# A change to a kernel

A Trainium2 kernel in Tile for eight cores. Each change is traced through the code before it is run; then its result is given, and at the end why.

## The inputs

From the reference program:

~~~python
kernel_name = 'mk_adaln_d1_jaxref_r8_f73b33'
~~~

The reference program's inputs, by name, type and shape, before any split over the cores:

~~~text
L0_attn_x: bfloat16 [16, 256, 256]
L0_attn_g_norm: bfloat16 [256]
L0_attn_Wq: bfloat16 [256, 2048]
L0_attn_Wkv: bfloat16 [256, 256]
L0_attn_Wout: bfloat16 [2048, 256]
L0_attn_g_out: bfloat16 [256]
L0_ffn_W_up: bfloat16 [256, 256]
L0_ffn_W_down: bfloat16 [256, 256]
L0_ffn_W_gate: bfloat16 [8, 256]
L0_ffn_W_expert: bfloat16 [256, 256]
L0_c: bfloat16 [16, 256]
L0_wmod: bfloat16 [256, 1536]
~~~

## The kernel

This version passes the check below.

~~~python
import concourse.bass as bass
import concourse.tile as tile
from concourse import mybir
from concourse.masks import make_identity
from concourse.libnrt import PhysicalAddress, logical_to_physical_core_id
from concourse.replica_groups import get_dma_mask_from_physical
F32 = mybir.dt.float32
BF = mybir.dt.bfloat16
AF = mybir.ActivationFunctionType
OP = mybir.AluOpType
H = 16
EPS = 1e-5
def input_shard_spec():
    m = ("core_a", "core_b", "hbm")
    return {"L0_attn_x": (m, None, None), "L0_c": (m, None)}
def kernel(tc, ins, outs):
    nc = tc.nc
    out = outs[0]
    x = ins["L0_attn_x"]
    c = ins["L0_c"]
    wmod = ins["L0_wmod"]
    g_norm = ins["L0_attn_g_norm"]
    g_out = ins["L0_attn_g_out"]
    Wq = ins["L0_attn_Wq"]
    Wkv = ins["L0_attn_Wkv"]
    Wout = ins["L0_attn_Wout"]
    Wup = ins["L0_ffn_W_up"]
    Wdn = ins["L0_ffn_W_down"]
    Wg = ins["L0_ffn_W_gate"]
    We = ins["L0_ffn_W_expert"]
    V, S, G, T = nc.vector, nc.scalar, nc.gpsimd, nc.tensor
    from contextlib import ExitStack
    PEONLY = {mybir.EngineType.PE}
    with ExitStack() as es:
        es.enter_context(nc.allow_low_precision("bf16 operands with fp32 accumulation"))
        cp = es.enter_context(tc.tile_pool(name="consts", bufs=1))
        wk = es.enter_context(tc.tile_pool(name="work", bufs=2))
        ps_s = es.enter_context(tc.psum_pool(name="ps_s", bufs=3))
        ps_o = es.enter_context(tc.psum_pool(name="ps_o", bufs=2))
        ps_a = es.enter_context(tc.psum_pool(name="ps_a", bufs=2))
        ps_w = es.enter_context(tc.psum_pool(name="ps_w", bufs=1))
        x_sb = cp.tile([128, 4, 256], BF, name="x_sb")
        xr = x.rearrange("b (p t) d -> p b t d", p=128)
        cT = cp.tile([128, 2, 2], BF, name="cT")
        wm = cp.tile([128, 2, 1536], BF, name="wm")
        wmr = wmod.rearrange("(k p) n -> p k n", p=128)
        gn = cp.tile([128, 2], BF, name="gn")
        wq = cp.tile([128, 2, 2048], BF, name="wq")
        wqr = Wq.rearrange("(k p) n -> p k n", p=128)
        wkv = cp.tile([128, 2, 256], BF, name="wkv")
        wo = cp.tile([128, H, 256], BF, name="wo")
        wup = cp.tile([128, 2, 256], BF, name="wup")
        wdn = cp.tile([128, 2, 256], BF, name="wdn")
        we = cp.tile([128, 2, 256], BF, name="we")
        wg = cp.tile([8, 256], BF, name="wg")
        go1 = cp.tile([1, 256], BF, name="go1")
        gob = cp.tile([128, 256], BF, name="gob")
        D = nc.sync
        for k in range(2):
            D.dma_start(out=cT[:, k, :], in_=c[:, k * 128 : (k + 1) * 128].rearrange("b p -> p b"))
        S.dma_start(out=wm[:, :, 0:512], in_=wmr[:, :, 0:512])
        S.preload_act_table_set("natural_log_exp_and_others")
        D.dma_start(out=x_sb[:, 0:2, :], in_=xr[:, 0])
        D.dma_start(out=x_sb[:, 2:4, :], in_=xr[:, 1])
        G.dma_start(out=go1[:], in_=g_out[:].unsqueeze(0))
        G.dma_start(out=gn[:], in_=g_norm.rearrange("(k p) -> p k", p=128))
        D.dma_start(out=wkv[:], in_=Wkv.rearrange("(k p) n -> p k n", p=128))
        D.dma_start(out=wq[:, :, 0:1024], in_=wqr[:, :, 0:1024])
        D.dma_start(out=wm[:, :, 512:1536], in_=wmr[:, :, 512:1536])
        D.dma_start(out=wq[:, :, 1024:2048], in_=wqr[:, :, 1024:2048])
        D.dma_start(out=wup[:], in_=Wup.rearrange("(k p) n -> p k n", p=128))
        D.dma_start(out=wdn[:], in_=Wdn.rearrange("(k p) n -> p k n", p=128))
        D.dma_start(out=we[:], in_=We.rearrange("(k p) n -> p k n", p=128))
        D.dma_start(out=wg[:], in_=Wg[:, :])
        D.dma_start(out=wo[:], in_=Wout.rearrange("(h p) n -> p h n", p=128))
        ones = cp.tile([128, 128], BF, name="ones")
        V.memset(ones[:], 1.0)
        ident = cp.tile([128, 128], BF, name="ident")
        make_identity(nc, ident[:])
        G.partition_broadcast(gob[:], go1[:], channels=128)
        eps_t = cp.tile([128, 1], F32, name="eps_t")
        V.memset(eps_t[:], EPS)
        epsq_t = cp.tile([128, 1], F32, name="epsq_t")
        V.memset(epsq_t[:], 1e-12 / 256.0)
        epsk_t = cp.tile([128, 1], F32, name="epsk_t")
        V.memset(epsk_t[:], 1e-12)
        v_sb = cp.tile([128, 4, 129], BF, name="v_sb")
        V.memset(v_sb[:, :, 128:129], 1.0)
        ec = cp.tile([128, 4], F32, name="ec")
        S.activation(ec[:], cT[:].rearrange("p k b -> p (k b)"), AF.Exp, scale=-1.0)
        V.tensor_scalar(ec[:], ec[:], 1.0, None, OP.add)
        rc = cp.tile([128, 4], F32, name="rc")
        V.reciprocal(rc[:], ec[:])
        sf = cp.tile([128, 4], F32, name="sf")
        V.tensor_mul(sf[:], cT[:].rearrange("p k b -> p (k b)"), rc[:])
        sTb = cp.tile([128, 2, 4, 128], BF, name="sTb")
        for b in range(2):
            V.tensor_copy(sTb[:, 0, b::2, :], sf[:, b::2].unsqueeze(2).to_broadcast([128, 2, 128]))
        def mod_bcast(pool, tag, lo, n, b, parts):
            p = pool.tile([128, 512], F32, name="pm", tag=tag)
            for u in range(parts):
                for k in range(2):
                    T.matmul(p[:, 0:n], lhsT=sTb[:, u, k * 2 + b, :], rhs=wm[:, k, lo : lo + n], start=(u == 0 and k == 0), stop=(u == parts - 1 and k == 1))
            return p
        warm = ps_s.tile([128, 512], F32, name="warm", tag="s")
        for i in range(60):
            T.matmul(warm[:, 0:128], lhsT=ones[:], rhs=ones[:], start=True, stop=True)
        pmod = [mod_bcast(ps_o, "o", 0, 512, b, 1) for b in range(2)]
        def rstd_of(var_ap, n, name):
            l = wk.tile([128, n], F32, name=name + "l", tag=name + "l")
            S.activation(l[:], var_ap, AF.Ln, bias=eps_t[:])
            r = wk.tile([128, n], F32, name=name + "r", tag=name + "r")
            S.activation(r[:], l[:], AF.Exp, scale=-0.5)
            return r
        def stats(src_list, name):
            n = len(src_list)
            mv = wk.tile([128, n, 2], F32, name=name + "mv", tag=name + "mv")
            for i, s in enumerate(src_list):
                st = wk.tile([128, 6], F32, name=name + "st", tag=name + "st", bufs=4)
                V.bn_stats(st[:], s)
                V.bn_aggr(mv[:, i, :], st[:])
            return mv, rstd_of(mv[:, :, 1], n, name)
        xnT = cp.tile([128, 2, 512], BF, name="xnT")
        kT = cp.tile([128, 4, 128], BF, name="kT")
        qs = cp.tile([128, 2, H, 256], BF, name="qs")
        qh = cp.tile([128, 2, H, 256], BF, name="qh")
        gnf = cp.tile([128, 2], F32, name="gnf")
        zt = {}
        def ln1(b):
            ts = [2 * b, 2 * b + 1]
            mv, rs = stats([x_sb[:, t, :] for t in ts], "ln1")
            for i, t in enumerate(ts):
                z = wk.tile([128, 256], F32, name="z", tag="z", bufs=4)
                V.tensor_scalar(z[:], x_sb[:, t, :], mv[:, i, 0:1], rs[:, i : i + 1], OP.subtract, OP.mult)
                zt[t] = z
        def front_v(b):
            ts = [2 * b, 2 * b + 1]
            hs = []
            for i, t in enumerate(ts):
                t1 = wk.tile([128, 256], F32, name="t1", tag="t1", bufs=4)
                V.scalar_tensor_tensor(t1[:], pmod[b][:, 256:512], 1.0, zt[t][:], OP.add, OP.mult)
                h1 = wk.tile([128, 256], F32, name="h1", tag="h1", bufs=4)
                V.tensor_add(h1[:], pmod[b][:, 0:256], t1[:])
                hs.append(h1)
            mv2, rs2 = stats([h[:] for h in hs], "ln2")
            xns = []
            for i, t in enumerate(ts):
                xn = wk.tile([128, 256], BF, name="xn", tag="xn", bufs=4)
                V.tensor_scalar(xn[:], hs[i][:], mv2[:, i, 0:1], rs2[:, i : i + 1], OP.subtract, OP.mult)
                xns.append(xn)
            return xns
        def front_t(b, xns):
            pt = ps_a.tile([128, 2, 256], BF, name="pt", tag="a")
            for i in range(2):
                for k in range(2):
                    T.transpose(pt[:, k, i * 128 : (i + 1) * 128], xns[i][:, k * 128 : (k + 1) * 128], ident[:])
            S.activation(xnT[:, 0, b * 256 : (b + 1) * 256], pt[:, 0, :], AF.Copy, scale=gnf[:, 0:1])
            V.tensor_scalar(xnT[:, 1, b * 256 : (b + 1) * 256], pt[:, 1, :], gnf[:, 1:2], None, OP.mult)
        khs = {}
        def kv_proj(b):
            p = ps_o.tile([128, 2, 256], F32, name="pkv", tag="o")
            kss = wk.tile([128, 2], F32, name="kss", tag="kss")
            for i in range(2):
                t = 2 * b + i
                for k in range(2):
                    T.matmul(p[:, i, :], lhsT=xnT[:, k, t * 128 : (t + 1) * 128], rhs=wkv[:, k, :], start=(k == 0), stop=(k == 1))
                junk = wk.tile([128, 128], BF, name="junk", tag="junk")
                S.activation(junk[:], p[:, i, 0:128], AF.Square, accum_out=kss[:, i : i + 1])
            V.tensor_copy(v_sb[:, 2 * b : 2 * b + 2, 0:128], p[:, :, 128:256])
            kl = wk.tile([128, 2], F32, name="kl", tag="kl")
            S.activation(kl[:], kss[:], AF.Ln, bias=epsk_t[:])
            kr = wk.tile([128, 2], F32, name="kr", tag="kr")
            S.activation(kr[:], kl[:], AF.Exp, scale=-0.5)
            for i in range(2):
                kh = wk.tile([128, 128], BF, name="kh", tag="kh")
                V.tensor_scalar(kh[:], p[:, i, 0:128], kr[:, i : i + 1], None, OP.mult)
                khs[2 * b + i] = kh
        def k_tr(b):
            ptk = ps_o.tile([128, 2, 128], BF, name="ptk", tag="o")
            for i in range(2):
                T.transpose(ptk[:, i, :], khs[2 * b + i][:], ident[:])
            V.tensor_copy(kT[:, 2 * b : 2 * b + 2, :], ptk[:])
        q2s = {}
        def qproj(b, p_):
            p = ps_a.tile([128, 2, 256], F32, name="pq", tag="a")
            for i in range(2):
                h = 2 * p_ + i
                for k in range(2):
                    T.matmul(p[:, i, :], lhsT=wq[:, k, h * 128 : (h + 1) * 128], rhs=xnT[:, k, b * 256 : (b + 1) * 256], start=(k == 0), stop=(k == 1))
            S.copy(qs[:, b, 2 * p_ : 2 * p_ + 2, :], p[:])
            q2 = wk.tile([128, 2, 256], BF, name="q2", tag="q2", bufs=8)
            V.tensor_mul(q2[:], qs[:, b, 2 * p_ : 2 * p_ + 2, :], qs[:, b, 2 * p_ : 2 * p_ + 2, :])
            q2s[b, p_] = q2
        def qnorm(b, g):
            pn = ps_a.tile([128, 2, 256], F32, name="pn", tag="a")
            for j in range(4):
                T.matmul(pn[32 * j : 32 * j + 32, :, :], lhsT=ones[:, 0:32], rhs=q2s[b, g * 4 + j][:], start=True, stop=True, tile_position=(0, 32 * j))
            ln_n = wk.tile([128, 2, 256], F32, name="ln_n", tag="ln_n")
            S.activation(ln_n[:], pn[:], AF.Ln, bias=epsq_t[:])
            rn = wk.tile([128, 2, 256], BF, name="rn", tag="rn")
            S.activation(rn[:], ln_n[:], AF.Exp, scale=-0.5)
            for j in range(4):
                rnb = wk.tile([128, 2, 256], BF, name="rnb", tag="rnb", bufs=4)
                G.partition_broadcast(rnb[:], rn[32 * j : 32 * j + 1, :, :], channels=128)
                hsl = slice(g * 8 + 2 * j, g * 8 + 2 * j + 2)
                V.tensor_mul(qh[:, b, hsl, :], qs[:, b, hsl, :], rnb[:])
        gate = cp.tile([128, 2, 2, 256], F32, name="gate")
        gag = cp.tile([128, 2, 256], F32, name="gag")
        fm = cp.tile([128, 4, 2], F32, name="fm")
        sT = cp.tile([128, 4], BF, name="sT")
        wupT = cp.tile([128, 2, 256], BF, name="wupT")
        wdnR = cp.tile([128, 2, 256], BF, name="wdnR")
        wdnT = cp.tile([128, 2, 2, 256], BF, name="wdnT")
        weg = cp.tile([128, 2, 2, 264], BF, name="weg")
        def late_lo():
            V.tensor_sub(sTb[:, 1], sf[:].unsqueeze(2).to_broadcast([128, 4, 128]), sTb[:, 0])
            V.tensor_copy(sT[:], sf[:])
        def late_gate(b, i):
            p = mod_bcast(ps_s, "s", (512, 1280)[i], 256, b, 2)
            ab = wk.tile([128, 256], F32, name="ab", tag="ab")
            S.activation(ab[:], p[:, 0:256], AF.Abs)
            G.tensor_scalar(ab[:], ab[:], 0.25, None, OP.max)
            sg = wk.tile([128, 256], F32, name="sg", tag="sg")
            V.tensor_scalar(sg[:], p[:, 0:256], 0.0, 2.0, OP.is_ge, OP.mult)
            G.tensor_scalar(sg[:], sg[:], -1.0, None, OP.add)
            G.tensor_mul(gate[:, i, b, :], sg[:], ab[:])
            if i == 0:
                G.tensor_mul(gag[:, b, :], gate[:, 0, b, :], gob[:])
        def late_rest():
            pf = ps_s.tile([128, 4, 2], F32, name="pf", tag="s")
            for j in range(4):
                for k in range(2):
                    T.matmul(pf[:, j, :], lhsT=wm[:, k, 768 + j * 128 : 896 + j * 128], rhs=sT[:, 2 * k : 2 * k + 2], start=(k == 0), stop=(k == 1))
            V.tensor_copy(fm[:, 0:2, :], pf[:, 0:2, :])
            V.tensor_scalar(fm[:, 2:4, :], pf[:, 2:4, :], 1.0, None, OP.add)
            for src, dst in ((wup, wupT), (wdn, wdnR)):
                pw = ps_s.tile([128, 2, 256], BF, name="pw", tag="s")
                for dk in range(2):
                    for ok in range(2):
                        T.transpose(pw[:, dk, ok * 128 : (ok + 1) * 128], src[:, ok, dk * 128 : (dk + 1) * 128], ident[:])
                S.copy(dst[:], pw[:])
            pg = ps_s.tile([128, 2, 8], BF, name="pg", tag="s")
            for k in range(2):
                T.transpose(pg[:, k, :], wg[:, k * 128 : (k + 1) * 128], ident[0:8, 0:8])
            for b in range(2):
                V.tensor_copy(weg[:, b, :, 256:264], pg[:])
                for k in range(2):
                    G.tensor_mul(wdnT[:, b, k, :], wdnR[:, k, :], gate[:, 1, b, :])
                    G.tensor_mul(weg[:, b, k, 0:256], we[:, k, :], gate[:, 1, b, :])
        mine = cp.tile([128, 4, 256], BF, name="mine")
        every = cp.tile([128, 8, 4, 256], BF, name="every")
        rden = cp.tile([128, 32, 2], F32, name="rden")
        ov = out.rearrange("(r b) (p t) d -> p r b t d", b=2, p=128)
        units = [(b, t, p) for b in range(2) for t in range(2) for p in range(8)]
        As, os_, pts, oTs, pws = {}, {}, {}, {}, {}
        def sim(u):
            b, t, p = units[u]
            ps = ps_s.tile([128, 2, 2, 128], F32, name="ps", tag="s")
            A = wk.tile([128, 2, 2, 128], BF, name="A", tag="A", bufs=3)
            for kc in range(2):
                T.matmul(ps[:, kc, :, :], lhsT=kT[:, b * 2 + kc, :], rhs=qh[:, b, 2 * p : 2 * p + 2, t * 128 : (t + 1) * 128], start=True, stop=True)
            S.activation(A[:], ps[:], AF.Exp, scale=16.0)
            As[u] = A
        def av(u):
            b, t, p = units[u]
            po = ps_o.tile([128, 2, 256], F32, name="po", tag="o")
            for i in range(2):
                for kc in range(2):
                    T.matmul(po[:, i, 0:129], lhsT=As[u][:, kc, i, :], rhs=v_sb[:, b * 2 + kc, :], start=(kc == 0), stop=(kc == 1))
            V.reciprocal(rden[:, u, :], po[:, :, 128])
            o = wk.tile([128, 2, 128], BF, name="o", tag="o", bufs=4)
            V.tensor_mul(o[:], po[:, :, 0:128], rden[:, u, :].unsqueeze(2).to_broadcast([128, 2, 128]))
            os_[u] = o
        def otr(u):
            if u % 2 == 0:
                pts[u // 2] = ps_a.tile([128, 4, 128], BF, name="po2", tag="a")
            pt = pts[u // 2]
            for i in range(2):
                T.transpose(pt[:, (u % 2) * 2 + i, :], os_[u][:, i, :], ident[:])
            if u % 2 == 1:
                oT = wk.tile([128, 4, 128], BF, name="oT", tag="oT", bufs=4)
                S.copy(oT[:], pt[:])
                oTs[u // 2] = oT
        def wout(u2):
            b, t, p = units[2 * u2]
            if p == 0:
                pws[2 * b + t] = ps_w.tile([128, 256], F32, name="pwo", tag="w")
            pw = pws[2 * b + t]
            for i in range(4):
                h = 2 * p + i
                T.matmul(pw[:], lhsT=oTs[u2][:, i, :], rhs=wo[:, h, :], start=(h == 0), stop=(h == H - 1))
        st_ = {}
        def ffn_ln(t):
            b = t // 2
            pw = pws[t]
            mv, rs = stats([pw[:]], "ln3")
            t2 = wk.tile([128, 256], F32, name="t2", tag="t2")
            V.scalar_tensor_tensor(t2[:], pw[:], mv[:, 0, 0:1], gag[:, b, :], OP.subtract, OP.mult)
            x1 = wk.tile([128, 256], F32, name="x1", tag="x1", bufs=4)
            V.scalar_tensor_tensor(x1[:], t2[:], rs[:], x_sb[:, t, :], OP.mult, OP.add)
            mv, rs = stats([x1[:]], "ln4")
            y = wk.tile([128, 256], BF, name="y", tag="y")
            V.tensor_scalar(y[:], x1[:], mv[:, 0, 0:1], rs[:], OP.subtract, OP.mult)
            st_[t] = (x1, y)
        def ffn_tr(t):
            b = t // 2
            x1, y = st_[t]
            pt = ps_a.tile([128, 2, 128], BF, name="pt2", tag="a")
            for k in range(2):
                T.transpose(pt[:, k, :], y[:, k * 128 : (k + 1) * 128], ident[:])
            hT = wk.tile([128, 2, 128], BF, name="hT", tag="hT")
            S.activation(hT[:, 0, :], pt[:, 0, :], AF.Identity, scale=fm[:, 2, b : b + 1], bias=fm[:, 0, b : b + 1])
            V.tensor_scalar(hT[:, 1, :], pt[:, 1, :], fm[:, 3, b : b + 1], fm[:, 1, b : b + 1], OP.mult, OP.add)
            st_[t] = (x1, hT)
        def ffn_up(t):
            b = t // 2
            x1, hT = st_[t]
            pu = ps_a.tile([128, 2, 128], F32, name="pu", tag="a")
            for ok in range(2):
                for k in range(2):
                    T.matmul(pu[:, ok, :], lhsT=wupT[:, k, ok * 128 : (ok + 1) * 128], rhs=hT[:, k, :], start=(k == 0), stop=(k == 1))
            uT = wk.tile([128, 2, 128], BF, name="uT", tag="uT")
            S.activation(uT[:], pu[:], AF.Relu)
            pe = ps_a.tile([128, 264], F32, name="pe", tag="a")
            for k in range(2):
                T.matmul(pe[:], lhsT=hT[:, k, :], rhs=weg[:, b, k, :], start=(k == 0), stop=(k == 1))
            m8 = wk.tile([128, 8], F32, name="m8", tag="m8")
            V.max(m8[:], pe[:, 256:264])
            nm = wk.tile([128, 1], F32, name="nm", tag="nm")
            V.tensor_scalar(nm[:], m8[:, 0:1], -1.0, None, OP.mult)
            e2 = wk.tile([128, 2], F32, name="e2", tag="e2")
            es_ = wk.tile([128, 1], F32, name="es_", tag="es_")
            S.activation(e2[:], m8[:, 0:2], AF.Exp, bias=nm[:], accum_out=es_[:])
            er = wk.tile([128, 1], F32, name="er", tag="er")
            V.reciprocal(er[:], es_[:])
            sw = wk.tile([128, 1], F32, name="sw", tag="sw")
            V.tensor_mul(sw[:], es_[:], er[:])
            t3 = wk.tile([128, 256], F32, name="t3", tag="t3")
            V.scalar_tensor_tensor(t3[:], pe[:, 0:256], sw[:], x1[:], OP.mult, OP.add)
            st_[t] = (t3, uT)
        def ffn_dn(t):
            b = t // 2
            t3, uT = st_[t]
            pdn = ps_a.tile([128, 256], F32, name="pdn", tag="a")
            for ok in range(2):
                T.matmul(pdn[:], lhsT=uT[:, ok, :], rhs=wdnT[:, b, ok, :], start=(ok == 0), stop=(ok == 1))
            V.tensor_add(mine[:, t, :], pdn[:], t3[:])
        def send(cc):
            for arm in tc.SwitchCoreId([mybir.EngineType.Pool, mybir.EngineType.SP], n=128):
                r = arm.logical % 8
                dst = logical_to_physical_core_id(arm.logical - r, arm.node_id_4)
                pa = PhysicalAddress.from_phys(dst, node_id=arm.node_id_4)
                mask = get_dma_mask_from_physical(int(arm) % 128, dst)
                for t in range(4):
                    if r != 0:
                        cc.remote_dma(every[:, r, t, :], mine[:, t, :], remote_sem=cc.sems[t], pid=pa.pnc, routing_id=pa.rid, dma_engine_mask=mask)
                    else:
                        nc.sync.dma_start(out=ov[:, 0, t // 2, t % 2], in_=mine[:, t, :])
                        if t == 0:
                            cc.wait_entry_barrier(synchronizes=[every[:]])
                        n = 0
                        for q in range(1, 8):
                            src = logical_to_physical_core_id(arm.logical + q, arm.node_id_4)
                            n += bin(get_dma_mask_from_physical(src, int(arm) % 128)).count("1")
                        cc.wait_inc(cc.sems[t], n, acquire=[every[:, :, t, :]])
                        nc.sync.dma_start(out=ov[:, 1:8, t // 2, t % 2], in_=every[:, 1:8, t, :])
        with tc.collective(replica_groups=[list(range(8))], shared_outs=[every[:]], sems=4) as cc:
            ln1(0)
            xn0 = front_v(0)
            V.tensor_copy(gnf[:], gn[:])
            front_t(0, xn0)
            with tc.manual_schedule(engines=PEONLY):
                qproj(0, 0)
                kv_proj(0)
                qproj(0, 1)
                qproj(0, 2)
                k_tr(0)
                ln1(1)
                xn1 = front_v(1)
                late_lo()
                qproj(0, 3)
                qproj(0, 4)
                qnorm(0, 0)
                late_gate(0, 0)
                qproj(0, 5)
                front_t(1, xn1)
                late_gate(0, 1)
                qproj(0, 6)
                kv_proj(1)
                qproj(0, 7)
                k_tr(1)
                late_gate(1, 0)
                late_gate(1, 1)
                qnorm(0, 1)
                late_rest()
                n = 32
                for s in range(n + 16):
                    if s < n:
                        sim(s)
                    if s < 8:
                        qproj(1, s)
                    if s == 4:
                        qnorm(1, 0)
                    if s == 8:
                        qnorm(1, 1)
                    if 0 <= s - 1 < n:
                        av(s - 1)
                    if 0 <= s - 2 < n:
                        otr(s - 2)
                    u = s - 4
                    if 0 <= u < n and u % 2 == 1:
                        wout(u // 2)
                    for t in range(4):
                        e = s - (8 * t + 11)
                        if e == 0:
                            ffn_ln(t)
                        if e == 4:
                            ffn_tr(t)
                        if e == 5:
                            ffn_up(t)
                        if e == 6:
                            ffn_dn(t)
            send(cc)
~~~

## The check

Each version is built for the chip and then run in the instruction-level simulator with its race detector on. The run must end, and the outputs must be finite and agree with the reference within bounds. A version can fail by a data race, a semaphore race, a deadlock, NaN or inf, wrong values, a read of memory that it has not written, or a refusal by the build. The simulator fills memory that was never written with NaN and refuses most reads of bytes that still belong to an earlier tile. Tile gives a tile its slot at its first write; tiles of one tag take their slots in the order in which the code first writes them, while other ready work may be reordered; a deadlock over slots is found when the kernel is built.

## Change 1, to the kernel above

~~~diff
--- before.py
+++ after.py
@@ -2,6 +2,7 @@
 import concourse.tile as tile
 from concourse import mybir
 from concourse.masks import make_identity
+from concourse.library_config import all_libraries
 from concourse.libnrt import PhysicalAddress, logical_to_physical_core_id
 from concourse.replica_groups import get_dma_mask_from_physical
 F32 = mybir.dt.float32
@@ -31,6 +32,7 @@
     V, S, G, T = nc.vector, nc.scalar, nc.gpsimd, nc.tensor
     from contextlib import ExitStack
     PEONLY = {mybir.EngineType.PE}
+    FRONT = {mybir.EngineType.PE, mybir.EngineType.DVE, mybir.EngineType.Activation}
     with ExitStack() as es:
         es.enter_context(nc.allow_low_precision("bf16 operands with fp32 accumulation"))
         cp = es.enter_context(tc.tile_pool(name="consts", bufs=1))
@@ -56,18 +58,18 @@
         go1 = cp.tile([1, 256], BF, name="go1")
         gob = cp.tile([128, 256], BF, name="gob")
         D = nc.sync
-        for k in range(2):
-            D.dma_start(out=cT[:, k, :], in_=c[:, k * 128 : (k + 1) * 128].rearrange("b p -> p b"))
+        D.dma_start(out=cT[:, 0, :], in_=c[:, 0:128].rearrange("b p -> p b"))
+        S.dma_start(out=cT[:, 1, :], in_=c[:, 128:256].rearrange("b p -> p b"))
+        D.dma_start(out=x_sb[:, 0:2, :], in_=xr[:, 0])
         S.dma_start(out=wm[:, :, 0:512], in_=wmr[:, :, 0:512])
         S.preload_act_table_set("natural_log_exp_and_others")
-        D.dma_start(out=x_sb[:, 0:2, :], in_=xr[:, 0])
         D.dma_start(out=x_sb[:, 2:4, :], in_=xr[:, 1])
+        D.dma_start(out=wm[:, :, 512:1536], in_=wmr[:, :, 512:1536])
+        D.dma_start(out=wkv[:], in_=Wkv.rearrange("(k p) n -> p k n", p=128))
+        D.dma_start(out=gn[:], in_=g_norm.rearrange("(k p) -> p k", p=128))
+        D.dma_start(out=wq[:, :, 0:1024], in_=wqr[:, :, 0:1024])
+        D.dma_start(out=wq[:, :, 1024:2048], in_=wqr[:, :, 1024:2048])
         G.dma_start(out=go1[:], in_=g_out[:].unsqueeze(0))
-        G.dma_start(out=gn[:], in_=g_norm.rearrange("(k p) -> p k", p=128))
-        D.dma_start(out=wkv[:], in_=Wkv.rearrange("(k p) n -> p k n", p=128))
-        D.dma_start(out=wq[:, :, 0:1024], in_=wqr[:, :, 0:1024])
-        D.dma_start(out=wm[:, :, 512:1536], in_=wmr[:, :, 512:1536])
-        D.dma_start(out=wq[:, :, 1024:2048], in_=wqr[:, :, 1024:2048])
         D.dma_start(out=wup[:], in_=Wup.rearrange("(k p) n -> p k n", p=128))
         D.dma_start(out=wdn[:], in_=Wdn.rearrange("(k p) n -> p k n", p=128))
         D.dma_start(out=we[:], in_=We.rearrange("(k p) n -> p k n", p=128))
@@ -77,6 +79,7 @@
         V.memset(ones[:], 1.0)
         ident = cp.tile([128, 128], BF, name="ident")
         make_identity(nc, ident[:])
+        G.load_library(all_libraries[10])
         G.partition_broadcast(gob[:], go1[:], channels=128)
         eps_t = cp.tile([128, 1], F32, name="eps_t")
         V.memset(eps_t[:], EPS)
@@ -84,28 +87,33 @@
         V.memset(epsq_t[:], 1e-12 / 256.0)
         epsk_t = cp.tile([128, 1], F32, name="epsk_t")
         V.memset(epsk_t[:], 1e-12)
+        zero_t = cp.tile([128, 1], F32, name="zero_t")
+        V.memset(zero_t[:], 0.0)
         v_sb = cp.tile([128, 4, 129], BF, name="v_sb")
         V.memset(v_sb[:, :, 128:129], 1.0)
         ec = cp.tile([128, 4], F32, name="ec")
-        S.activation(ec[:], cT[:].rearrange("p k b -> p (k b)"), AF.Exp, scale=-1.0)
-        V.tensor_scalar(ec[:], ec[:], 1.0, None, OP.add)
         rc = cp.tile([128, 4], F32, name="rc")
-        V.reciprocal(rc[:], ec[:])
         sf = cp.tile([128, 4], F32, name="sf")
-        V.tensor_mul(sf[:], cT[:].rearrange("p k b -> p (k b)"), rc[:])
         sTb = cp.tile([128, 2, 4, 128], BF, name="sTb")
-        for b in range(2):
-            V.tensor_copy(sTb[:, 0, b::2, :], sf[:, b::2].unsqueeze(2).to_broadcast([128, 2, 128]))
+        sT = cp.tile([128, 4], BF, name="sT")
+        def silu():
+            cf = cT[:].rearrange("p k b -> p (k b)")
+            S.activation(ec[:], cf, AF.Exp, scale=-1.0)
+            V.tensor_scalar(ec[:], ec[:], 1.0, None, OP.add)
+            V.reciprocal(rc[:], ec[:])
+            V.tensor_mul(sf[:], cf, rc[:])
+            V.tensor_copy(sTb[:, 0, 0::2, :], sf[:, 0::2].unsqueeze(2).to_broadcast([128, 2, 128]))
+            S.copy(sTb[:, 0, 1::2, :], sf[:, 1::2].unsqueeze(2).to_broadcast([128, 2, 128]))
+        def silu_lo():
+            for i in range(4):
+                S.activation(sTb[:, 1, i, :], sTb[:, 0, i, :], AF.Identity, scale=-1.0, bias=sf[:, i : i + 1])
         def mod_bcast(pool, tag, lo, n, b, parts):
             p = pool.tile([128, 512], F32, name="pm", tag=tag)
             for u in range(parts):
                 for k in range(2):
                     T.matmul(p[:, 0:n], lhsT=sTb[:, u, k * 2 + b, :], rhs=wm[:, k, lo : lo + n], start=(u == 0 and k == 0), stop=(u == parts - 1 and k == 1))
             return p
-        warm = ps_s.tile([128, 512], F32, name="warm", tag="s")
-        for i in range(60):
-            T.matmul(warm[:, 0:128], lhsT=ones[:], rhs=ones[:], start=True, stop=True)
-        pmod = [mod_bcast(ps_o, "o", 0, 512, b, 1) for b in range(2)]
+        pmod = {}
         def rstd_of(var_ap, n, name):
             l = wk.tile([128, n], F32, name=name + "l", tag=name + "l")
             S.activation(l[:], var_ap, AF.Ln, bias=eps_t[:])
@@ -126,27 +134,54 @@
         qh = cp.tile([128, 2, H, 256], BF, name="qh")
         gnf = cp.tile([128, 2], F32, name="gnf")
         zt = {}
-        def ln1(b):
+        def ln1_stats(b):
             ts = [2 * b, 2 * b + 1]
-            mv, rs = stats([x_sb[:, t, :] for t in ts], "ln1")
+            mv = wk.tile([128, 2, 2], F32, name="mv1", tag="mv1")
             for i, t in enumerate(ts):
+                st = wk.tile([128, 6], F32, name="st1", tag="st1", bufs=4)
+                V.bn_stats(st[:], x_sb[:, t, :])
+                V.bn_aggr(mv[:, i, :], st[:])
+            return mv, rstd_of(mv[:, :, 1], 2, "ln1")
+        def ln1_z(b, mv, rs, acts):
+            for i in range(2):
+                t = 2 * b + i
                 z = wk.tile([128, 256], F32, name="z", tag="z", bufs=4)
-                V.tensor_scalar(z[:], x_sb[:, t, :], mv[:, i, 0:1], rs[:, i : i + 1], OP.subtract, OP.mult)
+                if acts[i]:
+                    nm = wk.tile([128, 1], F32, name="nmr", tag="nmr")
+                    V.scalar_tensor_tensor(nm[:], mv[:, i, 0:1], -1.0, rs[:, i : i + 1], OP.mult, OP.mult)
+                    S.activation(z[:], x_sb[:, t, :], AF.Identity, scale=rs[:, i : i + 1], bias=nm[:])
+                else:
+                    V.tensor_scalar(z[:], x_sb[:, t, :], mv[:, i, 0:1], rs[:, i : i + 1], OP.subtract, OP.mult)
                 zt[t] = z
-        def front_v(b):
-            ts = [2 * b, 2 * b + 1]
-            hs = []
-            for i, t in enumerate(ts):
+        def front_h(b):
+            t1s, hs = [], []
+            for i in range(2):
                 t1 = wk.tile([128, 256], F32, name="t1", tag="t1", bufs=4)
-                V.scalar_tensor_tensor(t1[:], pmod[b][:, 256:512], 1.0, zt[t][:], OP.add, OP.mult)
+                V.scalar_tensor_tensor(t1[:], pmod[b][:, 256:512], 1.0, zt[2 * b + i][:], OP.add, OP.mult)
+                t1s.append(t1)
+            for i in range(2):
                 h1 = wk.tile([128, 256], F32, name="h1", tag="h1", bufs=4)
-                V.tensor_add(h1[:], pmod[b][:, 0:256], t1[:])
+                V.tensor_add(h1[:], pmod[b][:, 0:256], t1s[i][:])
                 hs.append(h1)
-            mv2, rs2 = stats([h[:] for h in hs], "ln2")
+            mv = wk.tile([128, 2, 2], F32, name="mv2", tag="mv2")
+            sts = []
+            for i in range(2):
+                st = wk.tile([128, 6], F32, name="st2", tag="st2", bufs=4)
+                V.bn_stats(st[:], hs[i][:])
+                sts.append(st)
+            for i in range(2):
+                V.bn_aggr(mv[:, i, :], sts[i][:])
+            return hs, mv, rstd_of(mv[:, :, 1], 2, "ln2")
+        def front_x(b, hs, mv, rs, acts):
             xns = []
-            for i, t in enumerate(ts):
+            for i in range(2):
                 xn = wk.tile([128, 256], BF, name="xn", tag="xn", bufs=4)
-                V.tensor_scalar(xn[:], hs[i][:], mv2[:, i, 0:1], rs2[:, i : i + 1], OP.subtract, OP.mult)
+                if acts[i]:
+                    nm = wk.tile([128, 1], F32, name="nmx", tag="nmx")
+                    V.scalar_tensor_tensor(nm[:], mv[:, i, 0:1], -1.0, rs[:, i : i + 1], OP.mult, OP.mult)
+                    S.activation(xn[:], hs[i][:], AF.Identity, scale=rs[:, i : i + 1], bias=nm[:])
+                else:
+                    V.tensor_scalar(xn[:], hs[i][:], mv[:, i, 0:1], rs[:, i : i + 1], OP.subtract, OP.mult)
                 xns.append(xn)
             return xns
         def front_t(b, xns):
@@ -181,15 +216,15 @@
                 T.transpose(ptk[:, i, :], khs[2 * b + i][:], ident[:])
             V.tensor_copy(kT[:, 2 * b : 2 * b + 2, :], ptk[:])
         q2s = {}
-        def qproj(b, p_):
-            p = ps_a.tile([128, 2, 256], F32, name="pq", tag="a")
+        def qproj(b, p_, pool=None, tag="a", sq=None):
+            p = (pool or ps_a).tile([128, 2, 256], F32, name="pq", tag=tag)
             for i in range(2):
                 h = 2 * p_ + i
                 for k in range(2):
                     T.matmul(p[:, i, :], lhsT=wq[:, k, h * 128 : (h + 1) * 128], rhs=xnT[:, k, b * 256 : (b + 1) * 256], start=(k == 0), stop=(k == 1))
             S.copy(qs[:, b, 2 * p_ : 2 * p_ + 2, :], p[:])
             q2 = wk.tile([128, 2, 256], BF, name="q2", tag="q2", bufs=8)
-            V.tensor_mul(q2[:], qs[:, b, 2 * p_ : 2 * p_ + 2, :], qs[:, b, 2 * p_ : 2 * p_ + 2, :])
+            (sq or V).tensor_mul(q2[:], qs[:, b, 2 * p_ : 2 * p_ + 2, :], qs[:, b, 2 * p_ : 2 * p_ + 2, :])
             q2s[b, p_] = q2
         def qnorm(b, g):
             pn = ps_a.tile([128, 2, 256], F32, name="pn", tag="a")
@@ -207,26 +242,28 @@
         gate = cp.tile([128, 2, 2, 256], F32, name="gate")
         gag = cp.tile([128, 2, 256], F32, name="gag")
         fm = cp.tile([128, 4, 2], F32, name="fm")
-        sT = cp.tile([128, 4], BF, name="sT")
         wupT = cp.tile([128, 2, 256], BF, name="wupT")
         wdnR = cp.tile([128, 2, 256], BF, name="wdnR")
         wdnT = cp.tile([128, 2, 2, 256], BF, name="wdnT")
         weg = cp.tile([128, 2, 2, 264], BF, name="weg")
-        def late_lo():
-            V.tensor_sub(sTb[:, 1], sf[:].unsqueeze(2).to_broadcast([128, 4, 128]), sTb[:, 0])
-            V.tensor_copy(sT[:], sf[:])
-        def late_gate(b, i):
-            p = mod_bcast(ps_s, "s", (512, 1280)[i], 256, b, 2)
-            ab = wk.tile([128, 256], F32, name="ab", tag="ab")
-            S.activation(ab[:], p[:, 0:256], AF.Abs)
-            G.tensor_scalar(ab[:], ab[:], 0.25, None, OP.max)
-            sg = wk.tile([128, 256], F32, name="sg", tag="sg")
-            V.tensor_scalar(sg[:], p[:, 0:256], 0.0, 2.0, OP.is_ge, OP.mult)
-            G.tensor_scalar(sg[:], sg[:], -1.0, None, OP.add)
-            G.tensor_mul(gate[:, i, b, :], sg[:], ab[:])
-            if i == 0:
-                G.tensor_mul(gag[:, b, :], gate[:, 0, b, :], gob[:])
+        pgs = {}
+        def gate_mm(b):
+            p = ps_s.tile([128, 2, 256], F32, name="pgate", tag="s")
+            for i, lo in enumerate((512, 1280)):
+                for u in range(2):
+                    for k in range(2):
+                        T.matmul(p[:, i, :], lhsT=sTb[:, u, k * 2 + b, :], rhs=wm[:, k, lo : lo + 256], start=(u == 0 and k == 0), stop=(u == 1 and k == 1))
+            pgs[b] = p
+        def gate_ev(b):
+            p = pgs[b]
+            ab = wk.tile([128, 2, 256], F32, name="ab", tag="ab")
+            S.activation(ab[:], p[:], AF.Abs, scale=2.0)
+            sg = wk.tile([128, 2, 256], F32, name="sg", tag="sg")
+            V.tensor_scalar(sg[:], p[:], 0.0, -0.5, OP.is_ge, OP.add)
+            V.scalar_tensor_tensor(gate[:, :, b, :], ab[:], 0.5, sg[:], OP.max, OP.mult)
+            G.tensor_mul(gag[:, b, :], gate[:, 0, b, :], gob[:])
         def late_rest():
+            S.copy(sT[:], sf[:])
             pf = ps_s.tile([128, 4, 2], F32, name="pf", tag="s")
             for j in range(4):
                 for k in range(2):
@@ -252,21 +289,46 @@
         rden = cp.tile([128, 32, 2], F32, name="rden")
         ov = out.rearrange("(r b) (p t) d -> p r b t d", b=2, p=128)
         units = [(b, t, p) for b in range(2) for t in range(2) for p in range(8)]
-        As, os_, pts, oTs, pws = {}, {}, {}, {}, {}
+        Aq, os_, pts, oTs, pws, rdbs = {}, {}, {}, {}, {}, {}
+        pw_all = ps_w.tile([128, 2, 256], F32, name="pw_all", tag="w")
+        denmax = cp.tile([128, 4], F32, name="denmax")
+        rsum = cp.tile([128, 4], F32, name="rsum")
         def sim(u):
             b, t, p = units[u]
             ps = ps_s.tile([128, 2, 2, 128], F32, name="ps", tag="s")
-            A = wk.tile([128, 2, 2, 128], BF, name="A", tag="A", bufs=3)
+            if u % 2 == 0:
+                Aq[u // 2] = wk.tile([128, 2, 4, 128], BF, name="A", tag="A", bufs=8)
             for kc in range(2):
                 T.matmul(ps[:, kc, :, :], lhsT=kT[:, b * 2 + kc, :], rhs=qh[:, b, 2 * p : 2 * p + 2, t * 128 : (t + 1) * 128], start=True, stop=True)
-            S.activation(A[:], ps[:], AF.Exp, scale=16.0)
-            As[u] = A
+            i = 2 * (u % 2)
+            S.activation(Aq[u // 2][:, :, i : i + 2, :], ps[:], AF.Exp, scale=16.0)
+        def den(tl):
+            pd = ps_a.tile([128, 4, 128], F32, name="pd", tag="a")
+            for kc in range(2):
+                for j in range(4):
+                    T.matmul(pd[32 * j : 32 * j + 32, :, :], lhsT=ones[:, 0:32], rhs=Aq[4 * tl + j][:, kc, :, :], start=(kc == 0), stop=(kc == 1), tile_position=(0, 32 * j))
+            ld = wk.tile([128, 512], F32, name="ld", tag="ln_n")
+            S.activation(ld[:], pd[:].rearrange("p h q -> p (h q)"), AF.Ln, bias=zero_t[:])
+            rd = wk.tile([128, 512], BF, name="rd", tag="rn")
+            S.activation(rd[:], ld[:], AF.Exp, scale=-1.0)
+            for j in range(4):
+                rdb = wk.tile([128, 4, 128], BF, name="rdb", tag="rnb", bufs=4)
+                G.partition_broadcast(rdb[:], rd[32 * j : 32 * j + 1, :], channels=128)
+                rdbs[4 * tl + j] = rdb
+        def av_t(qd):
+            b = qd // 8
+            po = ps_o.tile([128, 4, 128], F32, name="po", tag="o")
+            for kc in range(2):
+                T.matmul(po[:], lhsT=v_sb[:, b * 2 + kc, 0:128], rhs=Aq[qd][:, kc, :, :], start=(kc == 0), stop=(kc == 1))
+            oT = wk.tile([128, 4, 128], BF, name="oT", tag="oT", bufs=7)
+            V.tensor_mul(oT[:], po[:], rdbs[qd][:])
+            oTs[qd] = oT
         def av(u):
             b, t, p = units[u]
             po = ps_o.tile([128, 2, 256], F32, name="po", tag="o")
             for i in range(2):
                 for kc in range(2):
-                    T.matmul(po[:, i, 0:129], lhsT=As[u][:, kc, i, :], rhs=v_sb[:, b * 2 + kc, :], start=(kc == 0), stop=(kc == 1))
+                    T.matmul(po[:, i, 0:129], lhsT=Aq[u // 2][:, kc, 2 * (u % 2) + i, :], rhs=v_sb[:, b * 2 + kc, :], start=(kc == 0), stop=(kc == 1))
             V.reciprocal(rden[:, u, :], po[:, :, 128])
             o = wk.tile([128, 2, 128], BF, name="o", tag="o", bufs=4)
             V.tensor_mul(o[:], po[:, :, 0:128], rden[:, u, :].unsqueeze(2).to_broadcast([128, 2, 128]))
@@ -278,24 +340,24 @@
             for i in range(2):
                 T.transpose(pt[:, (u % 2) * 2 + i, :], os_[u][:, i, :], ident[:])
             if u % 2 == 1:
-                oT = wk.tile([128, 4, 128], BF, name="oT", tag="oT", bufs=4)
+                oT = wk.tile([128, 4, 128], BF, name="oT", tag="oT", bufs=7)
                 S.copy(oT[:], pt[:])
                 oTs[u // 2] = oT
-        def wout(u2):
-            b, t, p = units[2 * u2]
+        def wout(qd):
+            b, t, p = units[2 * qd]
             if p == 0:
-                pws[2 * b + t] = ps_w.tile([128, 256], F32, name="pwo", tag="w")
+                pws[2 * b + t] = pw_all[:, t, :]
             pw = pws[2 * b + t]
             for i in range(4):
                 h = 2 * p + i
-                T.matmul(pw[:], lhsT=oTs[u2][:, i, :], rhs=wo[:, h, :], start=(h == 0), stop=(h == H - 1))
+                T.matmul(pw, lhsT=oTs[qd][:, i, :], rhs=wo[:, h, :], start=(h == 0), stop=(h == H - 1))
         st_ = {}
         def ffn_ln(t):
             b = t // 2
             pw = pws[t]
-            mv, rs = stats([pw[:]], "ln3")
+            mv, rs = stats([pw], "ln3")
             t2 = wk.tile([128, 256], F32, name="t2", tag="t2")
-            V.scalar_tensor_tensor(t2[:], pw[:], mv[:, 0, 0:1], gag[:, b, :], OP.subtract, OP.mult)
+            V.scalar_tensor_tensor(t2[:], pw, mv[:, 0, 0:1], gag[:, b, :], OP.subtract, OP.mult)
             x1 = wk.tile([128, 256], F32, name="x1", tag="x1", bufs=4)
             V.scalar_tensor_tensor(x1[:], t2[:], rs[:], x_sb[:, t, :], OP.mult, OP.add)
             mv, rs = stats([x1[:]], "ln4")
@@ -365,59 +427,80 @@
                         cc.wait_inc(cc.sems[t], n, acquire=[every[:, :, t, :]])
                         nc.sync.dma_start(out=ov[:, 1:8, t // 2, t % 2], in_=every[:, 1:8, t, :])
         with tc.collective(replica_groups=[list(range(8))], shared_outs=[every[:]], sems=4) as cc:
-            ln1(0)
-            xn0 = front_v(0)
-            V.tensor_copy(gnf[:], gn[:])
-            front_t(0, xn0)
+            with tc.manual_schedule(engines=FRONT):
+                warm = ps_s.tile([128, 512], F32, name="warm", tag="s")
+                for i in range(32):
+                    T.matmul(warm[:, 0:128], lhsT=ones[:], rhs=ones[:], start=True, stop=True)
+                silu()
+                mv0, rs0 = ln1_stats(0)
+                for b in range(2):
+                    pmod[b] = mod_bcast(ps_o, "o", 0, 512, b, 1)
+                ln1_z(0, mv0, rs0, (0, 1))
+                silu_lo()
+                gate_mm(0)
+                hs, mv2, rs2 = front_h(0)
+                mv1, rs1 = ln1_stats(1)
+                xn0 = front_x(0, hs, mv2, rs2, (0, 0))
+                S.copy(gnf[:], gn[:])
+                front_t(0, xn0)
             with tc.manual_schedule(engines=PEONLY):
+                ln1_z(1, mv1, rs1, (1, 1))
                 qproj(0, 0)
+                qproj(0, 1)
                 kv_proj(0)
-                qproj(0, 1)
-                qproj(0, 2)
+                qproj(0, 2, ps_s, "s")
+                hs, mv2, rs2 = front_h(1)
+                qproj(0, 3, ps_s, "s")
+                xn1 = front_x(1, hs, mv2, rs2, (1, 1))
+                gate_ev(0)
+                gate_mm(1)
+                qproj(0, 4)
                 k_tr(0)
-                ln1(1)
-                xn1 = front_v(1)
-                late_lo()
-                qproj(0, 3)
-                qproj(0, 4)
                 qnorm(0, 0)
-                late_gate(0, 0)
-                qproj(0, 5)
+                qproj(0, 5, ps_s, "s")
                 front_t(1, xn1)
-                late_gate(0, 1)
-                qproj(0, 6)
+                qproj(0, 6, sq=G)
+                gate_ev(1)
                 kv_proj(1)
-                qproj(0, 7)
-                k_tr(1)
-                late_gate(1, 0)
-                late_gate(1, 1)
+                qproj(0, 7, ps_s, "s")
                 qnorm(0, 1)
-                late_rest()
                 n = 32
+                W23 = {27: 8, 28: 9, 29: 10, 30: 11, 31: 12, 32: 13, 33: 14, 35: 15}
                 for s in range(n + 16):
                     if s < n:
                         sim(s)
                     if s < 8:
-                        qproj(1, s)
-                    if s == 4:
+                        qproj(1, s, sq=(V, G)[s % 2])
+                    if s == 2:
+                        k_tr(1)
+                    if s == 5:
                         qnorm(1, 0)
-                    if s == 8:
+                    if s == 9:
                         qnorm(1, 1)
-                    if 0 <= s - 1 < n:
+                    if s == 11:
+                        late_rest()
+                    for tl in range(2):
+                        e = s - 8 * tl - 9
+                        if e == 0:
+                            den(tl)
+                        if 4 <= e < 8:
+                            av_t(4 * tl + e - 4)
+                        if 6 <= e < 10:
+                            wout(4 * tl + e - 6)
+                    if 16 <= s - 1 < n:
                         av(s - 1)
-                    if 0 <= s - 2 < n:
+                    if 16 <= s - 2 < n:
                         otr(s - 2)
-                    u = s - 4
-                    if 0 <= u < n and u % 2 == 1:
-                        wout(u // 2)
+                    if s in W23:
+                        wout(W23[s])
                     for t in range(4):
-                        e = s - (8 * t + 11)
+                        e = s - ((18, 26, 30, 35)[t])
                         if e == 0:
                             ffn_ln(t)
-                        if e == 4:
+                        if e == 5:
                             ffn_tr(t)
-                        if e == 5:
+                        if e == 6:
                             ffn_up(t)
-                        if e == 6:
+                        if e == 7:
                             ffn_dn(t)
             send(cc)
~~~

### Trace

1. Hunks in order.
 - An import, `FRONT`, and reordered loads (`cT` half on `S`, `gn` from `G` to `D`).
 - `G.load_library(all_libraries[10])` and `zero_t`.
 - The silu code becomes `silu`/`silu_lo`, with `sT` declared earlier; `warm` and `pmod` move.
 - `ln1`/`front_v` split into `ln1_stats`, `ln1_z`, `front_h`, `front_x`.
 - `qproj` gains pool, tag and `sq`.
 - `late_gate` becomes `gate_mm`/`gate_ev` (one `ps_s` tile per b).
 - `A` becomes [128,2,4,128] with 8 buffers; `pw_all` is one `ps_w` bank; `den` and `av_t` are new; `oT` has 7 buffers.
 - The main schedule changes.

2. Front. Are all sources written first? `silu` reads both `cT` halves, each loaded by its own DMA into disjoint columns, which Tile tracks. It writes `sTb[:, 0, 0::2]` on DVE and `1::2` on Activation, covering indices 0 to 3. `silu_lo` writes `sTb[:, 1, i]` as -hi + sf[i], i = k*2+b, the same residual as the removed `tensor_sub`. `gate_mm(0)` follows it. `sT` is now written by `S.copy(sT[:], sf[:])` just before `pf` reads it. `gnf` is copied before `front_t(0)`. No read lacks a writer.

3. LN arithmetic. With `acts` set, Identity gives x*rs + (-mean*rs), equal to the subtract-multiply form. `zt[2]`, `zt[3]` come from `ln1_z(1)`, before `front_h(1)`. `nmr` has two buffers and three uses, each released by its activation. Values match.

4. Gate. `ab` = |2p|, `sg` = ±0.5, and max(2|p|, 0.5)*(±0.5) = ±max(|p|, 0.25), as before. `pgate` holds two groups in one bank: group i=0 runs its four matmuls before i=1 issues `start`. The Trainium skill's PSUM page says that such a start clears bits over the bank, not data, so the completed group survives. The split into hi and lo remains, so the sign decision keeps its precision.

5. Slots of `ps_o` (2). `pmod[0]`, `pmod[1]` fill both. `kv_proj(0)` needs one: `front_h(0)`, earlier, frees `pmod[0]`. `k_tr(0)` comes after `front_h(1)`, which frees `pmod[1]`. Later `po` tiles are read at once. In `ps_s` (3), `pgate` 0 stays over `qproj(0,2)` and `(0,3)`, leaving two slots; `gate_ev(0)` precedes `gate_mm(1)`. No cycle appears.

6. Slots of `ps_a` (2). Only `po2` spans steps: opened at s=18, closed at 19, and so on to 32/33. At s=24 `otr(22)` opens `pts[11]`, then `pu` and `pe` come in turn; `pe` takes the slot that `pu` frees after the Relu. Would a strict rotation give `pe` the open `po2` slot? The passing code has the same pattern at s=16 (`otr(14)`, `pu`, `pe`), and Tile's slots come from a free pool, so the freed slot serves. `den(1)` at s=17 precedes any `po2`.

7. `A` (8 slots). `Aq[0..7]` are first written at s=0,2,..,14. `Aq[8]` at s=16 needs one back: `den(0)` at 9 and `av_t(0)` at 13 finish `Aq[0]`. `Aq[12]` at 24 comes after `av_t(4)` at 21; `Aq[15]` at 30 after `av_t(7)` at 24. `den(0)` at s=9 reads quads 0..3, filled by `sim(7)`; `den(1)` at 17 reads 4..7, filled by `sim(15)`. `av(16)` at s=17 reads the half of `Aq[8]` that `sim(16)` wrote.

8. `oT` (7). Writing order: 0,1,2,3 (s=13..16), 8 (19), 4 and 9 (21), 5 (22), 6 and 10 (23), 7 (24), 11 (25), 12 (27) and on. At s=24 the live set is 8,9,10,5,6,7: six. `wout(5)`, `wout(6)`, `wout(7)` at 24, 25, 26 lower it; from 27 on `wout(8)` and its successors drain the rest. The last is 15, made at s=33, read at s=35. Seven suffice.

9. `rnb` (4). `qnorm(1,1)` and `den(0)` share s=9; the norm's products come first in code. The four `rdb` stay until `av_t(0..3)`, s=13..16, ahead of `den(1)` at 17. `q2` has eight: `qnorm(0,0)` and `(0,1)` free the b=0 tiles before `qproj(1,0)`. These orders close.

10. `den`. Do four interleaved groups in one bank destroy each other? For kc=0 each j has `start`, writing `pd[32 * j : 32 * j + 32]`; then kc=1 accumulates. The Trainium skill's PSUM page states that the zero region covers only the written quadrants, and that groups in different quadrants of a bank are independent. M=32 fills exactly one quadrant, so kc=0 data keeps its bits. All partitions of `pd` are written before Ln. `rd` row 32j holds 1/sum for quad 4*tl+j; columns are (head, query), matching `po` from `av_t`. The broadcast takes `rd` as [1,512] to [128,4,128]: equal count, 512; whether the builder wants equal rank is not printed.

11. `pw_all`. Two 256-column halves share one bank. `wout` runs 0..3 (s=15..18), 4..7 (23..26), 8..11 (27..30), 12..15 (31..35): groups never interleave. Does `wout(8)` overwrite `pws[0]` before its read? `ffn_ln(0)` is at s=18, ordered by Tile. `ffn_ln(1)` at 26 follows `wout(7)`; `ffn_ln(2)` at 30 reads half 0 while `wout(12)` at 31 starts half 1: the data remain, and Tile orders same-bank accesses of two engines within a tensor. `ffn_ln(3)` at 35 comes after `wout(15)` in code.

12. Tail. `y` has two buffers: written at 18, 26, 30, 35, read at 23, 31, 35, 40. At s=35 `ffn_tr(2)` precedes `ffn_ln(3)`. `ffn_dn(3)` at 42 is below 48. `k_tr(1)` at s=2 and `qnorm(1,1)` at s=9 precede `sim(16)`; `late_rest` at 11 precedes `ffn_tr(0)` at 23.

13. Legality and precision. `sq=G` reads and writes SBUF only. `zero_t` is memset. `denmax` and `rsum` are never read. `rd` in bf16 adds about 2^-9 relative error to half the attention, on the scale of the bf16 `o` and `oT`; `sw` is es*(1/es), about 1, so a routing decision that flips does not matter. PSUM stays at 3+2+2+1 = 8 banks; SBUF growth is about 13 KiB for `A` plus a few for `oT`, `ab` and `sg`. Which library `all_libraries[10]` names is not printed.

14. Weighing. No certain fault was found. The riskiest new access is the four-quadrant accumulation in `pd`, closed by the slices `pd[32 * j : 32 * j + 32]` with 32 columns each. What remains open is builder acceptance of the library call and the broadcast ranks. The forecast is a pass.

Verdict before the run: it passes the check (chance of passing: 76 in 100).

### Result

The version passed the check.

## Why change 1 passed

A near version deadlocked:

~~~text
concourse.bass_interp.DeadlockException: Deadlock detected!
Tile pwo_960 (needed by I-961, InstMatmult from kernel.py::352) is waiting for a slot of tag 'w' of pool 'ps_w' (bufs=1); all of that tag's slots are held by pwo_925.
If the tiles on a line above must be live at the same time, raise bufs= for their tag or give some of them another tag.
Core 0, ins I-962, InstMatmult from kernel.py::352 deadlocked waiting for instruction I-961, InstMatmult from kernel.py::352 to start in instruction I-962
Core 0, ins I-963, InstMatmult from kernel.py::352 deadlocked waiting for instruction I-962, InstMatmult from kernel.py::352 to start in instruction I-963
[cut]
~~~

From that version to this one (the hunks that bear on the fault; 2 others are left out):

~~~diff
--- before.py
+++ after.py
@@ -291,4 +291,5 @@
         units = [(b, t, p) for b in range(2) for t in range(2) for p in range(8)]
         Aq, os_, pts, oTs, pws, rdbs = {}, {}, {}, {}, {}, {}
+        pw_all = ps_w.tile([128, 2, 256], F32, name="pw_all", tag="w")
         denmax = cp.tile([128, 4], F32, name="denmax")
         rsum = cp.tile([128, 4], F32, name="rsum")
@@ -346,16 +347,16 @@
             b, t, p = units[2 * qd]
             if p == 0:
-                pws[2 * b + t] = ps_w.tile([128, 256], F32, name="pwo", tag="w")
+                pws[2 * b + t] = pw_all[:, t, :]
             pw = pws[2 * b + t]
             for i in range(4):
                 h = 2 * p + i
-                T.matmul(pw[:], lhsT=oTs[qd][:, i, :], rhs=wo[:, h, :], start=(h == 0), stop=(h == H - 1))
+                T.matmul(pw, lhsT=oTs[qd][:, i, :], rhs=wo[:, h, :], start=(h == 0), stop=(h == H - 1))
         st_ = {}
         def ffn_ln(t):
             b = t // 2
             pw = pws[t]
-            mv, rs = stats([pw[:]], "ln3")
+            mv, rs = stats([pw], "ln3")
             t2 = wk.tile([128, 256], F32, name="t2", tag="t2")
-            V.scalar_tensor_tensor(t2[:], pw[:], mv[:, 0, 0:1], gag[:, b, :], OP.subtract, OP.mult)
+            V.scalar_tensor_tensor(t2[:], pw, mv[:, 0, 0:1], gag[:, b, :], OP.subtract, OP.mult)
             x1 = wk.tile([128, 256], F32, name="x1", tag="x1", bufs=4)
             V.scalar_tensor_tensor(x1[:], t2[:], rs[:], x_sb[:, t, :], OP.mult, OP.add)
@@ -465,4 +466,5 @@
                 qnorm(0, 1)
                 n = 32
+                W23 = {27: 8, 28: 9, 29: 10, 30: 11, 31: 12, 32: 13, 33: 14, 35: 15}
                 for s in range(n + 16):
                     if s < n:
@@ -490,9 +492,8 @@
                     if 16 <= s - 2 < n:
                         otr(s - 2)
-                    u = s - 4
-                    if 16 <= u < n and u % 2 == 1:
-                        wout(u // 2)
+                    if s in W23:
+                        wout(W23[s])
                     for t in range(4):
-                        e = s - ((18, 26, 27, 35)[t])
+                        e = s - ((18, 26, 30, 35)[t])
                         if e == 0:
                             ffn_ln(t)
~~~

The place that could most easily have broken is the single `ps_w` slot, tag `w`, `bufs=1`. In the near version each t-group opened its own tile, `ps_w.tile([128, 256], F32, name="pwo", tag="w")`.

There the old condition `u = s - 4`, `u % 2 == 1` put `wout(8)` at s=21, between `wout(3)` (s=18) and `wout(4)` (s=23). Group 2 thus took slot `w` at s=21, and group 1, opened by `wout(4)`, asked for it at s=23. The old loop calls `wout(12)` at s=29, `ffn_ln(2)` at 27, although `wout(11)` also runs at 27, so those are in order. The message says one `pwo` waits while another `pwo` holds all slots. By the order of the code the holder is group 2, opened at s=21, and the waiter is group 1, opened at s=23 on the in-order PE queue; group 0 was finished and read at s=18. Group 2's remaining matmuls (`wout(9)` at 23, 10 at 25, 11 at 27) come after group 1's first, so its slot cannot be freed.

In this version `pw_all` is one tile for all groups, so no slot is requested again. `W23` starts group 2 at s=27, after `wout(7)` at 26 and `ffn_ln(1)` at 26. That also keeps one group's start from clearing another open group's bits in the shared bank, by the PSUM page's zero-region rule.

On a chip. No chip run of this version is shown, and a pass in the simulator leaves that open.

The trace in hindsight. Step 11 decided it: one `pw_all` tile, with `wout` quads 0..3, 4..7, 8..11, 12..15 at s=15..18, 23..26, 27..30, 31..35, never interleaved. The recount agrees (s=34 has none).

Step 8 says "At s=24 the live set is 8,9,10,5,6,7: six". Before s=24's `wout(5)` that count holds, and seven buffers cover it.

Step 6 leaned on "Tile's slots come from a free pool". Steps 10 and 13 left the rank of the `rd` broadcast and the unprinted `all_libraries[10]` open; the pass settles both for the build and simulator only.

To carry over. When accumulation groups on a one-buffer PSUM tag are rescheduled, list each group's first and last matmul by loop step and check, for the slot, that no group starts before the previous one is finished and read, and, for the bits a start clears in one bank and quadrant, that none starts before the previous one is finished.
